# Gated recurrent layer with residual, shared expert and top-two routed experts

A Trainium2 kernel in raw Bass, and a series of changes to it. Each change is traced through the code, then its result is given.

The kernel runs 64 recurrent steps with a residual kept in `acc`, then a shared expert and four routed experts, of which the gate picks two per batch. The expert weights and hidden chunks are split into a high and a low part: ScalarE writes the high part, VectorE the low part (GpSimd for some of the shared expert's chunks), and the tensor engine accumulates the products in PSUM. SyncE streams weight pieces into a ring of three `stage` buffers, from which they are split into two alternating weight buffers. The routed work is cut into five runs of groups, each a `Fori` loop whose bounds come from `starts`; every group passes through eight hidden chunks, and its bank in `zy` alternates with the group number. Counting semaphores such as `l1_done`, `ghi_done`, `glo_done`, `l2_done` and `y_read` order the engines by chunk and by group.

## The inputs

The reference program's inputs, by name, type and shape:

~~~text
x: float32 [64, 64, 256]
cond_1024: float32 [64, 256]
L0_cond_weight: float32 [512, 512]
L0_cond_bias: float32 [512]
L1_cond_gate_w: float32 [768, 4]
L1_cond_gate_b: float32 [4]
L1_cond_time_w: float32 [256, 8]
L1_cond_time_b: float32 [8]
L1_cond_ew1: float32 [4, 256, 1024]
L1_cond_eb1: float32 [4, 1024]
L1_cond_ew2: float32 [4, 1024, 256]
L1_cond_eb2: float32 [4, 256]
L1_cond_sw1: float32 [256, 1024]
L1_cond_sb1: float32 [1024]
L1_cond_sw2: float32 [1024, 256]
L1_cond_sb2: float32 [256]
~~~

## The kernel

This version passes the check below. Parts that the changes do not touch are left out, as marked.

~~~python
from contextlib import ExitStack
import concourse.bass as bass
from concourse import mybir
F32 = mybir.dt.float32
F32R = mybir.dt.float32r
BF16 = mybir.dt.bfloat16
I32 = mybir.dt.int32
ALU = mybir.AluOpType
ACT = mybir.ActivationFunctionType
AX_X = mybir.AxisListType.X
P = 128
B = 64
T = 64
D = 256
K = D // P
E = 4
HID = 1024
NCH = HID // P
GT = 8
NG = T // GT
NS = NG + 1
QT = 4
SLOTS = 8
WIDE = 12
LAST = 10
HEAD = T // 3
PROP = T - 2 * HEAD
EARLY = [0, 5, 10]
IN_RANGE = "a slot holds the number of the one batch that took it, or 0 or 1"
PHASES = [(0, 0, LAST), (1, 0, 6), (1, 6, LAST)]
LOW_LAG = 3
MAXG = (2 * B + (SLOTS - 1) * E + 3) // SLOTS
NSLOT = MAXG * WIDE
PIECE = 512
KEEP = 448
WCOLS = K * HID
RING = 3
ORDER = [E, 0, 3, 1, 2]
RUNS = [(0, 1, T, T), (0, 2, 2 * HEAD, PROP), (HEAD, 1, T, T - HEAD), (0, 1, T, T)]
TOKS = [n * length for _, n, _, length in RUNS]
MASKED_EXPERT, MASKED_STEP = 1, HEAD
PROP_AT = 2 * HEAD
assert PROP == HEAD + 1
RUN_OF = [0, 0, 3, 1, 2]
WEIGHTS_OF = [1, 1, 2, 3, 4]
LOADS = [2, None, 3, 4, None]
NQ = len(RUN_OF)
END = NQ - 1
SHORT = 5
SPLIT, SPLIT_E = 3, 2
assert RUN_OF[SPLIT] == ORDER[SPLIT_E + 1] == MASKED_EXPERT
PER = [SLOTS, SHORT, SLOTS, WIDE, LAST]
PAIR = 2 * WIDE - 1
COLS = [TOKS[e] * p - (PROP if q == SPLIT else 0) for q, (e, p) in enumerate(zip(RUN_OF, PER))]
MANY = 4096
LESS = SLOTS - SHORT
FEWEST = 3
NC, NJ = 7, 8
def over(values, n):
    return [v for v in values if v < B] + [MANY] * (n - sum(v < B for v in values))
GROUP_AT = [over([SLOTS * j - LESS * a for j in range(FEWEST + a // 3, B)], NC) for a in (1, 2, 3)]
# ... lines 62 to 64 left out
NCNT = len(GROUP_AT)
FIRST_RUN = [[-1, 1, 1, 0, 0, 0, FEWEST + 1 - LESS], [1, 0, 0, 0, 0, 0, FEWEST], [1, 0, 0, 1, 0, 0, FEWEST + 1],
             [1, 0, 0, 1, 1, 0, FEWEST + 2], [1, 0, 0, 1, 1, 1, FEWEST + 3]]
START_OF = [[0] * (NCNT + 1), *FIRST_RUN[1:4], FIRST_RUN[0], FIRST_RUN[4]]
COL_OF = [0, 4, 1, 2, 3, 5]
JUMP_AT = [[SLOTS * j for j in range(1, NJ + 1)], over([SLOTS * j for j in range(1, B)], NJ),
           over([PAIR * j for j in range(1, B)], NJ), over([LAST * j for j in range(1, B)], NJ)]
JUMP = [WIDE - SLOTS, WIDE - SLOTS, 1, WIDE - LAST]
CUT_AT = [j * PAIR + WIDE - 1 for j in range(3)]
assert CUT_AT[-1] + PAIR >= B and COLS[SPLIT] <= 512
POS_AT, LIST_AT = 2, 5
C_FIRST = [2, 3, 0, 1]
FIRST_PIECES = [0, 2, 4, 1, 3, 5, 6, 7]
PIECE_AT = {3: [0], 4: [1], 5: [2, 3], 6: [4], 7: [5], GT: [6], GT + 1: [7]}
PUT_OFF = [[], [], [], [0, 1], [2, 3], [4, 5], [6, 7], [8, 9], [10, 11], [12, 13], [14, 15], [16, 17],
           [18, 20], [19, 21], [22], [23]]
X_PARTS = [[0, 1], [2], [3], []]
X_HIGH_AT = {1: [GT, GT + 1], 2: [GT + 2, GT + 3]}
DVE_LOW = {6: 2, 7: 5, 8: SLOTS}
BOUNDS_AT = {9: (1, 2), 10: (3, 4), 11: (5,)}
C_TRI = 0
C_IOTA = C_TRI + B
C_BIDX = C_IOTA + NSLOT
C_EIGHTS = C_BIDX + 1
C_TIE = C_EIGHTS + NCNT * NC
C_CUM = C_TIE + E * E
C_JUMP = C_CUM + (NQ + 1) * (NCNT + 1)
C_BY = C_JUMP + E * NJ
C_CUT = C_BY + E
C_MASK = C_CUT + len(CUT_AT)
C_END = C_MASK + WIDE + 1
S_B1, S_B2, S_GW, S_TW, S_GB, S_TB, S_B0 = 0, 40, 50, 74, 90, 94, 102
S_END = 106
def cond_resid_kernel(nc, x, w0, w_exp, small, consts, out):
    ctx = ExitStack()
    with ctx:
        def sb(name, shape, dt=F32):
            return ctx.enter_context(nc.sbuf_tensor(name, shape, dt))
        def psum(name, shape):
            return ctx.enter_context(nc.psum_tensor(name, shape, F32))
        def sem(name):
            return ctx.enter_context(nc.semaphore(name))
# ... lines 107 to 128 left out
        h_r = sb("h_r", [P, K, B])
        h_b = sb("h_b", [P, 3, K, B], BF16)
        seg = sb("seg", [P, 3, K, B])
        con = sb("con", [P, C_END])
        turn = sb("turn", [P, 2])
        gs = sb("gs", [P, 96])
        w_col, w_bias = gs[:, 0:LAST], gs[:, LAST:2 * LAST]
        bias_z = gs[:, 82:82 + 2 * K]
        silu = con[:, 0:K * B]
        rest = g_f
        cmp_c = h_r[:, 0, 0:NCNT * NC].rearrange("p (e s) -> p e s", s=NC)
        cmp_j = h_r[0:B, 0, 0:E * NJ].rearrange("p (e s) -> p e s", s=NJ)
        ones_f = d_t[:].rearrange("p k b -> p (k b)")
# ... lines 142 to 195 left out
        sel_done, pos_mm, starts_done, pick_done, list_mm, batches_done = (
            sem(n) for n in ("sel_done", "pos_mm", "starts_done", "pick_done", "list_mm", "batches_done"))
        pick_w_done, weight_mm = sem("pick_w_done"), sem("weight_mm")
        dve_math = sem("dve_math")
        gather_done, yw_done, add_done = sem("gather_done"), sem("yw_done"), sem("add_done")
        head_ready, out_ready = sem("head_ready"), sem("out_ready")
        col_done, w_ready, yw_last = sem("col_done"), sem("w_ready"), sem("yw_last")
        NP = 2 * WCOLS // PIECE
        def w_of(i):
            return w_buf[i % 2]
        def kept(part, j, n):
            return w_of(E + 1)[:, part, j * KEEP:j * KEEP + n]
        def chunk_of(j, n, keep):
            if keep:
                return kept(0, j, n), kept(1, j, n)
            return g_hi[:, j % 2, 0:n], g_lo[:, j % 2, 0:n]
        def raw_of(j, n, keep):
            if keep and j % 4 >= 2:
                return stage[:, j % 2, 0:n]
            return g_f[:, j % 2, 0:n]
        def group_bounds(eng, which=range(1, NQ + 1)):
            eng.wait_ge(starts_done, 1)
            return [eng.value_load(starts[0:1, COL_OF[q]:COL_OF[q] + 1], min_val=0, max_val=MAXG) for q in which]
        def y_bank(r):
            return [zy[:, bass.ds(((r + 1) % 2) * K + 2 + k, 1), :].rearrange("p i n -> p (i n)") for k in range(K)]
        def steps_of(q):
            if isinstance(q, int) and q in (0, NS - 1):
                return slice(0, QT) if q == 0 else slice(T - QT, T)
            return bass.ds(q * GT - QT, GT)
        def width(q):
            return (QT if isinstance(q, int) and q in (0, NS - 1) else GT) * B
        def chunk_at(g, i):
            return (g - 1, i + QT) if i < QT else (g, i - QT)
        def first_chunks(i):
            return {QT + 1: [0, 1], QT + 2: [2], QT + 3: [3]}.get(i, [])
        def piece_at(n):
            c = FIRST_PIECES[n] if n < NP else n % NP
            return slice(c * PIECE, (c + 1) * PIECE)
        def pieces_at(j):
            return [[], [0], [1], [2], [3], [4], [5], [6, 7]][j]
        def tokens_of(t, e, b):
            first, n, step, length = RUNS[e]
            v = t[..., first:first + n * length, bass.ds(b, 1)]
            if len(v.shape) == 5:
                v = v.rearrange("p s k (i t) b -> p (s k) i (t b)", i=n)
            else:
                v = v.rearrange("p k (i t) b -> p k i (t b)", i=n)
            return bass.AP(v.tensor, v.offset, [list(v.ap[0]), list(v.ap[1]), [step * B, n], [B, length]])
        def half_of(t, par, b):
            v = t[..., bass.ds(par * PROP_AT, PROP), bass.ds(b, 1)]
            if len(v.shape) == 5:
                return v.rearrange("p s k t b -> p (s k) (t b)")
            return v.rearrange("p k t b -> p k (t b)")
        def slot_cols(q, s):
            n = TOKS[RUN_OF[q]]
            return slice(s * n, COLS[q] if s == PER[q] - 1 else (s + 1) * n)
        def masked_steps(t):
            v = t[:, :, MASKED_STEP:MASKED_STEP + 1]
            return bass.AP(v.tensor, v.offset, [list(v.ap[0]), list(v.ap[1]), [TOKS[MASKED_EXPERT], WIDE]])
        block = ctx.enter_context(nc.Block())
        @block.sync
        def _(sp):
            sp.dma_start(raw_w0[:, K:2 * K], w0[:, K * 2 * D:2 * K * 2 * D].rearrange("p (k n) -> p k n", k=K)).then_inc(s_wh, 16)
            sp.dma_start(acc[:, :, 0:QT], x[:, :, 0:QT]).then_inc(s_x0, 16)
            sp.dma_start(acc[:, :, QT:GT], x[:, :, QT:GT]).then_inc(s_x4, 16)
            sp.dma_start(acc[:, :, GT:T // 2], x[:, :, GT:T // 2]).then_inc(s_x1, 16)
            for n in range(len(ORDER) * NP):
                if n == RING:
                    sp.wait_ge(wx_split, K)
                    sp.wait_ge(wh_split, K)
                    sp.wait_ge(raw_read, 1)
                    sp.dma_start(acc[:, :, T // 2:T], x[:, :, T // 2:T]).then_inc(s_x2, 16)
                    sp.dma_start(con[:], consts).then_inc(s_con, 16)
                if n >= RING:
                    sp.wait_ge(piece_done, n - RING + 1)
                sp.dma_start(stage[:, n % RING], w_exp[ORDER[n // NP], :, piece_at(n)]).then_inc(piece_in[n % RING], 16)
            sp.wait_ge(head_ready, 1)
            sp.dma_start(out[:, :, 0:HEAD], acc[:, :, 0:HEAD]).then_inc(s_out, 16)
            for k in range(K):
                sp.wait_ge(out_ready, k + 1)
                sp.dma_start(out[:, k, HEAD:T], acc[:, k, HEAD:T]).then_inc(s_out, 16)
            sp.wait_ge(s_out, 16 * (1 + K))
        @block.gpsimd
        def _(pool):
            def x_low(s):
                pool.tensor_tensor(x_hl[:, 1, :, bass.ds(s, 1), :], acc[:, :, bass.ds(s, 1), :],
                                   x_hl[:, 0, :, bass.ds(s, 1), :].bitcast(F32), ALU.subtract).then_inc(xs_done, 1)
            def split_x(s, own):
                pool.tensor_copy(x_hl[:, 0, :, bass.ds(s, 1), :], acc[:, :, bass.ds(s, 1), :]).then_inc(xs_hi, 1)
                pool.wait_ge(xs_hi, own)
                x_low(s)
# ... lines 287 to 295 left out
            def head_sum(s):
                a = acc[:, :, s, :]
                pool.wait_ge(h3_done, s + 2)
                pool.tensor_tensor(a, a, h_f[:, 1 - s % 2], ALU.add).then_inc(x1_sum, 1)
            def head_low(s):
                pool.wait_ge(x1a_hi, s + 1)
                pool.tensor_tensor(x_hl[:, 1, :, s, :], acc[:, :, s, :], x_hl[:, 0, :, s, :].bitcast(F32),
                                   ALU.subtract).then_inc(x1_done, 1)
            def add_seg(s, nth):
                a = acc[:, :, bass.ds(s, 1), :].rearrange("p k t b -> p k (t b)")
                sg = seg[:, bass.ds((s * 3 + 2) // 64, 1)].rearrange("p s k b -> p (s k) b")
                pool.wait_ge(seg_done, nth)
                pool.tensor_tensor(sg, sg, a, ALU.add).then_inc(seg_done, 1)
# ... lines 309 to 383 left out
        def first_z(a):
            return hp[a][:, 0:2 * K * B].rearrange("p (k t b) -> p k t b", k=K, t=2)
        def z_of(s, i, buf, a):
            if isinstance(s, int) and s < 2:
                return first_z(a)[:, :, s]
            return zb[:, buf, a, :, i % QT, :]
        @block.scalar
        def _(act):
            def seed(buf, done):
                act.activation(zy[:, 2 * buf:2 * buf + 2].rearrange("p a (m n) -> p (a m) n", m=K),
                               bias_z.unsqueeze(2).to_broadcast([P, 2 * K, QT * B]), ACT.Copy).then_inc(done, 1)
            def seed_next(a):
                act.activation(zb[:, 0, a, :, 2:QT].rearrange("p m t b -> p m (t b)"),
                               bias_z[:, a * K:(a + 1) * K].unsqueeze(2).to_broadcast([P, K, (QT - 2) * B]), ACT.Copy).then_inc(seeded_next, 1)
            def seed_half(buf, a, done):
                act.activation(zy[:, 2 * buf + a].rearrange("p (m n) -> p m n", m=K),
                               bias_z[:, a * K:(a + 1) * K].unsqueeze(2).to_broadcast([P, K, QT * B]), ACT.Copy).then_inc(done, 1)
# ... lines 401 to 409 left out
            def gelu_chunk(g, j, e, n, very_first=False, keep=False):
                c = g * NCH + j
                act.wait_ge(l1_done, c + 1)
                if not very_first:
                    act.wait_ge(glo_done, c - 3 if keep and j >= 2 else c - 1)
                act.activation(raw_of(j, n, keep), hp[j % 2][:, 0:n], ACT.Gelu_apprx_tanh,
                               bias=par[:, S_B1 + e * NCH + j:S_B1 + e * NCH + j + 1]).then_inc(gelu_done, 1)
                act.wait_ge(gelu_done, c + 1)
                if keep:
                    act.wait_ge(l2_done, c - NCH + 1)
                elif not very_first:
                    act.wait_ge(l2_done, c - 1)
                act.activation(chunk_of(j, n, keep)[0], raw_of(j, n, keep), ACT.Copy).then_inc(ghi_done, 1)
            def x_high(t):
                act.activation(x_hl[:, 0, :, t, :], acc[:, :, t, :], ACT.Copy).then_inc(xa_hi, 1)
            def piece_high(n):
                act.wait_ge(piece_in[n % RING], 16 * (n // RING + 1))
                act.activation(w_of(n // NP)[:, 0, piece_at(n)], stage[:, n % RING], ACT.Copy).then_inc(piece_hi, 1)
# ... lines 428 to 431 left out
            act.wait_ge(s_first, 16)
            act.activation(uc[:, 0], h_f[:, 0], ACT.Tanh, scale=0.5).then_inc(silu_t, 1)
            act.wait_ge(opened, 1)
            act.activation(hp[1][:, 0:2 * K * B].rearrange("p (k n) -> p k n", k=K),
                           par[:, S_B0 + K:S_B0 + 2 * K].unsqueeze(2).to_broadcast([P, K, 2 * B]), ACT.Copy).then_inc(seeded_first, 1)
            act.wait_ge(s_wh, 16)
            for k in range(K):
                act.activation(wh[:, 0, k], raw_w0[:, K + k], ACT.Copy).then_inc(wh_first, 1)
            act.wait_ge(bias_ready, 1)
            act.wait_ge(opened, 2)
            seed_next(1)
            for k in range(K):
                act.wait_ge(wh_rest, k + 1)
                act.activation(wh[:, 1, k], rest[:, k], ACT.Copy).then_inc(wh_mid, 1)
            for i in range(GT):
                tanh(i, i, i // QT)
                if i == 0:
                    seed_next(0)
                    act.wait_ge(s_wx, 16)
                    for k in range(K):
                        act.activation(wx[:, 0, k], raw_w0[:, k], ACT.Copy).then_inc(wx_hi, 1)
                if i == 1:
                    act.wait_ge(s_x4, 16)
                    act.activation(x_hl[:, 0, :, QT:GT], acc[:, :, QT:GT], ACT.Copy).then_inc(x4_hi, 1)
                    act.wait_ge(opened, 3)
                    seed_half(1, 0, seeded_next)
# ... lines 458 to 462 left out
                if i:
                    act.wait_ge(x1_sum, i)
                    act.activation(x_hl[:, 0, :, i - 1, :], acc[:, :, i - 1, :], ACT.Copy).then_inc(x1a_hi, 1)
                for n in PIECE_AT.get(i, []):
                    piece_high(n)
# ... lines 468 to 489 left out
            for c in range(T - QT, NS * NCH):
                if c == T - QT + 1:
                    act.wait_ge(nmax_done, 1)
                    act.activation(ex, logit, ACT.Exp, bias=nmax).then_inc(exp_done, 1)
                gelu_chunk(c // NCH, c % NCH, E, width(c // NCH))
            sv = [0] + group_bounds(act)
            for q in range(NQ):
                e = RUN_OF[q]
                n = COLS[q]
                with act.Fori(sv[q], sv[q + 1]) as r:
# ... lines 500 to 502 left out
                    elif q < END:
# ... lines 504 to 506 left out
                        with act.Else():
                            for j in range(NCH):
                                gelu_chunk(r + NS, j, e, n)
                                if pieces_at(j) == [0]:
                                    act.wait_ge(l2_done, (r + NS) * NCH)
                                for m in pieces_at(j):
                                    piece_high(LOADS[q] * NP + m)
                    else:
                        for j in range(NCH):
                            if j == 2:
                                act.wait_ge(piece_done, len(ORDER) * NP)
                            gelu_chunk(r + NS, j, e, n, keep=True)
            n = TOKS[RUN_OF[END]]
            act.wait_ge(w_ready, 1)
            for i in range(1, len(PHASES)):
                k, a, b = PHASES[i]
                if i < len(PHASES) - 1:
                    act.wait_ge(part_done, (sv[NQ] + NS) * 2)
                else:
                    act.wait_ge(l2_done, (sv[NQ] + NS) * NCH)
                for s in range(a, b):
                    c = slice(s * n, (s + 1) * n)
                    bank = y_rest if i == 2 else zy[:, bass.ds((sv[NQ] % 2) * K + 2 + k, 1), :].rearrange("p i n -> p (i n)")
                    act.activation(y_w[:, k, c], bank[:, c], ACT.Identity, bias=w_bias[:, s:s + 1],
                                   scale=w_col[:, s:s + 1]).then_inc(yw_last, 1)
        @block.vector
        def _(dve):
            count = [0]
            def link(ins):
                count[0] += 1
                ins.then_inc(dve_math, 1)
                dve.wait_ge(dve_math, count[0])
            def split_lo(g, j, n, keep=False):
                c = g * NCH + j
                hi, lo = chunk_of(j, n, keep)
                dve.wait_ge(ghi_done, c + 1)
                dve.tensor_tensor(lo, raw_of(j, n, keep), hi.bitcast(F32), ALU.subtract).then_inc(glo_done, 1)
            def piece_low(n):
                w = w_of(n // NP)
                dve.wait_ge(piece_hi, n + 1)
                dve.tensor_tensor(w[:, 1, piece_at(n)], stage[:, n % RING], w[:, 0, piece_at(n)].bitcast(F32),
                                  ALU.subtract).then_inc(piece_done, 1)
# ... lines 549 to 556 left out
            def cell(s, i, first=False):
# ... lines 558 to 562 left out
                dve.scalar_tensor_tensor(out=d_t[:], in0=uc[:, 0], scalar=1.0, in1=d_t[:],
                                         op0=ALU.add, op1=ALU.mult).then_inc(q_done, 1)
                dve.wait_ge(q_done, s + 1)
                dve.scalar_tensor_tensor(out=h_b[:, 0], in0=d_t[:], scalar=0.5, in1=uc[:, 1],
                                         op0=ALU.mult, op1=ALU.add).then_inc(h1_done, 1)
                if not first:
                    dve.wait_ge(x1_sum, s - 1)
                dve.scalar_tensor_tensor(out=h_f[:, 1 - i % 2], in0=d_t[:], scalar=0.5, in1=uc[:, 1],
                                         op0=ALU.mult, op1=ALU.add).then_inc(h_done, 1)
                split_state(s, h_f[:, 1 - i % 2])
            def shared_out(g, y):
                dve.wait_ge(l2_done, (g + 1) * NCH)
                dve.wait_ge(x1_done, T if isinstance(g, int) and g == NS - 1 else g * GT + QT)
                for k in range(K):
                    a = acc[:, k, steps_of(g), :].rearrange("p t b -> p (t b)")
                    last = dve.scalar_tensor_tensor(out=a, in0=y[k][:, 0:width(g)], scalar=par[:, S_B2 + E * K + k:S_B2 + E * K + k + 1],
                                                    in1=a, op0=ALU.add, op1=ALU.add)
                last.then_inc(y_read, 1)
            dve.memset(gs[:, 65:66], 0.0).then_inc(warm_ready, 1)
            dve.wait_ge(s_first, 16)
            dve.tensor_scalar(bias_z[:, 0:K], par[:, S_B0:S_B0 + K], 1.0, None, ALU.add)
            dve.tensor_copy(bias_z[:, K:2 * K], par[:, S_B0 + K:S_B0 + 2 * K]).then_inc(bias_ready, 1)
            dve.wait_ge(opened, 1)
            dve.tensor_scalar(hp[0][:, 0:2 * K * B].rearrange("p (k n) -> p k n", k=K),
                              par[:, S_B0:S_B0 + K].unsqueeze(2).to_broadcast([P, K, 2 * B]), 1.0, None, ALU.add).then_inc(seeded_first, 1)
            for state in (h_done, h1_done, h2_done, hr_done, h3_done):
                dve.sem_inc(state, 1)
            dve.sem_inc(xs_done, QT)
            dve.wait_ge(silu_t, 1)
            link(dve.scalar_tensor_tensor(out=uc[:, 1], in0=uc[:, 0], scalar=1.0, in1=h_f[:, 0], op0=ALU.add, op1=ALU.mult))
            dve.tensor_scalar(silu, uc[:, 1], 0.5, None, ALU.mult).then_inc(silu_done, 1)
            for k in range(K):
                dve.wait_ge(wh_first, k + 1)
# ... lines 596 to 599 left out
            for i in range(GT):
# ... lines 601 to 604 left out
                if i == K:
                    dve.wait_ge(x4_hi, 1)
                    dve.tensor_tensor(x_hl[:, 1, :, QT:GT].rearrange("p k t b -> p k (t b)"),
                                      acc[:, :, QT:GT].rearrange("p k t b -> p k (t b)"),
                                      x_hl[:, 0, :, QT:GT].rearrange("p k t b -> p k (t b)").bitcast(F32), ALU.subtract).then_inc(x4_done, 1)
                if i == 1:
                    dve.wait_ge(mod_mm, 1)
# ... lines 612 to 643 left out
            def gate_means():
# ... lines 645 to 649 left out
                link(dve.tensor_scalar(agg[:, 0], agg[:, 0], 1.0 / T, None, ALU.mult))
                dve.tensor_scalar(agg[:, 1:3], agg[:, 1:3], 1.0 / (HEAD + PROP), None, ALU.mult).then_inc(agg_done, 1)
            def gate_logits():
                dve.wait_ge(gate_mm, 1)
# ... lines 654 to 656 left out
                link(dve.tensor_reduce(nmax, logit, AX_X, ALU.max))
                dve.tensor_scalar(nmax, nmax, -1.0, None, ALU.mult).then_inc(nmax_done, 1)
            def gate_choice():
                dve.wait_ge(exp_done, 1)
# ... lines 661 to 670 left out
                link(dve.tensor_reduce(rank, rank4, AX_X, ALU.add))
                dve.tensor_scalar(sel, rank, 1.5, None, ALU.is_lt).then_inc(sel_done, 1)
                dve.wait_ge(sel_done, 1)
                link(dve.tensor_tensor(wsel, sel, score, ALU.mult))
# ... lines 675 to 678 left out
            def gate_slots():
# ... lines 680 to 683 left out
                                       con[:, C_EIGHTS:C_EIGHTS + NCNT * NC].rearrange("p (e s) -> p e s", s=NC), ALU.is_gt))
                dve.memset(ngr[:, NCNT:NCNT + 1], 1.0)
                link(dve.tensor_reduce(ngr[:, 0:NCNT], cmp_c, AX_X, ALU.add))
                link(dve.tensor_tensor(cum, ngr.unsqueeze(1).to_broadcast([P, NQ + 1, NCNT + 1]),
                                       con[:, C_CUM:C_CUM + (NQ + 1) * (NCNT + 1)].rearrange("p (q j) -> p q j", q=NQ + 1), ALU.mult))
                link(dve.tensor_reduce(start_f, cum, AX_X, ALU.add))
                dve.tensor_copy(starts, start_f).then_inc(starts_done, 1)
                pos = gp[0:B, E:2 * E]
                jump = con[0:B, C_JUMP:C_JUMP + E * NJ].rearrange("p (e s) -> p e s", s=NJ)
                dve.tensor_scalar(more, iota[:, 1:1 + NJ], full[0:B], 0.0, ALU.subtract, ALU.max)
                link(dve.tensor_tensor(cut3, pos[:, SPLIT_E:SPLIT_E + 1].to_broadcast([B, len(CUT_AT)]),
                                       con[0:B, C_CUT:C_CUT + len(CUT_AT)], ALU.is_equal))
                link(dve.scalar_tensor_tensor(out=jump[:, 0], in0=more, scalar=-float(LESS), in1=jump[:, 0],
                                              op0=ALU.mult, op1=ALU.add))
                link(dve.tensor_tensor(cmp_j, pos.unsqueeze(2).to_broadcast([B, E, NJ]), jump, ALU.is_ge))
                dve.tensor_reduce(cut, cut3, AX_X, ALU.add)
                link(dve.tensor_reduce(before, cmp_j, AX_X, ALU.add))
                dve.tensor_scalar(past, before[:, 0:1], full[0:B], 0.0, ALU.subtract, ALU.max)
                dve.tensor_scalar(cut, cut, 2.0 * MANY, WIDE - 2.0 * MANY, ALU.mult, ALU.add)
                link(dve.tensor_scalar(gslot, start_f[0:B, 0:E], float(WIDE), float(MANY), ALU.mult, ALU.add))
                link(dve.tensor_tensor(before, before, con[0:B, C_BY:C_BY + E], ALU.mult))
                dve.scalar_tensor_tensor(out=before[:, 0:1], in0=past, scalar=float(LESS), in1=before[:, 0:1],
                                         op0=ALU.mult, op1=ALU.add)
                link(dve.scalar_tensor_tensor(out=gslot, in0=sel, scalar=-float(MANY), in1=gslot, op0=ALU.mult, op1=ALU.add))
                link(dve.tensor_tensor(gslot, gslot, gp[0:B, E:2 * E], ALU.add))
                link(dve.tensor_tensor(gslot, gslot, before, ALU.add))
                dve.tensor_tensor(gslot2, gslot[:, SPLIT_E:SPLIT_E + 1], cut, ALU.add)
                link(dve.tensor_scalar(pick, iota, gslot[:, 0:1], None, ALU.is_equal))
                for q in range(1, E):
                    link(dve.scalar_tensor_tensor(out=pick, in0=iota, scalar=gslot[:, q:q + 1], in1=pick,
# ... lines 714 to 716 left out
            def gate_weights():
                link(dve.tensor_scalar(pick_w, iota, gslot[:, 0:1], wsel[:, 0:1], ALU.is_equal, ALU.mult))
                for q in range(1, E):
                    link(dve.tensor_scalar(cmp_w, iota, gslot[:, q:q + 1], wsel[:, q:q + 1], ALU.is_equal, ALU.mult))
                    link(dve.tensor_tensor(pick_w, pick_w, cmp_w, ALU.add))
                link(dve.tensor_scalar(cmp_w, iota, gslot2, wsel[:, SPLIT_E:SPLIT_E + 1], ALU.is_equal, ALU.mult))
                dve.tensor_tensor(pick_w, pick_w, cmp_w, ALU.add).then_inc(pick_w_done, 1)
            def gather_first():
                n = TOKS[RUN_OF[0]]
                bs = nc.values_load_multi_w_load_instructions(slot_b[0:1, WIDE:WIDE + SLOTS], engines=(mybir.EngineType.DVE,), min_val=0, max_val=B - 1,
                                                                  skip_runtime_bounds_check_because=IN_RANGE)[1]
                at = 0
                for j, upto in DVE_LOW.items():
                    for s in range(at, upto):
                        dst = xg[:, 0, :, :, s * n:(s + 1) * n].rearrange("p s k (a n) -> p (s k) a n", a=RUNS[RUN_OF[0]][1])
                        last = dve.tensor_copy(dst, tokens_of(x_hl, RUN_OF[0], bs[s]))
                    if upto == SLOTS:
                        last.then_inc(gather_done, 1)
                    at, c = upto, T - QT + j
                    dve.wait_ge(glo_done, c)
                    split_lo(c // NCH, c % NCH, width(c // NCH))
            dve.wait_ge(s_con, 16)
# ... lines 739 to 746 left out
                              lists[0:1, 0:NSLOT].rearrange("p (a n) -> p a n", n=2), parity, ALU.max).then_inc(batches_done, 1)
            dve.wait_ge(batches_done, 1)
            gather_first()
            shared_out(NS - 2, yp)
            gate_weights()
            sv = [0] + group_bounds(dve)
            def weigh_phase(r, q, i):
                e, n = RUN_OF[q], TOKS[RUN_OF[q]]
                k, a, b = PHASES[i]
                bank = y_rest if i == 2 else y_bank(r)[k]
                dve.scalar_tensor_tensor(
                    out=y_w[:, k, a * n:b * n].rearrange("p (s n) -> p s n", n=n),
                    in0=bank[:, a * n:b * n].rearrange("p (s n) -> p s n", n=n),
                    scalar=par[:, S_B2 + e * K + k:S_B2 + e * K + k + 1],
                    in1=slot_w[:, bass.ds(r * WIDE + a, b - a)].unsqueeze(2).to_broadcast([P, b - a, n]),
                    op0=ALU.add, op1=ALU.mult).then_inc(yw_done, 1)
            def weigh(r, q):
                e, n, per = RUN_OF[q], TOKS[RUN_OF[q]], PER[q] - (q == SPLIT)
                dve.wait_ge(l2_done, (r + NS + 1) * NCH)
                dve.wait_ge(add_done, (r + 1) * WIDE + 1)
                if q == END:
                    for i in range(len(PHASES)):
                        weigh_phase(r, q, i)
                else:
                    ws = slot_w[:, bass.ds(r * WIDE, per)].unsqueeze(2).to_broadcast([P, per, n])
                    for k in range(K):
                        b2 = par[:, S_B2 + e * K + k:S_B2 + e * K + k + 1]
                        last = dve.scalar_tensor_tensor(
                            out=y_w[:, k, 0:per * n].rearrange("p (s n) -> p s n", n=n),
                            in0=y_bank(r)[k][:, 0:per * n].rearrange("p (s n) -> p s n", n=n),
                            scalar=b2, in1=ws, op0=ALU.add, op1=ALU.mult)
                        if q == SPLIT:
                            last = dve.scalar_tensor_tensor(
                                out=y_w[:, k, per * n:COLS[q]], in0=y_bank(r)[k][:, per * n:COLS[q]], scalar=b2,
                                in1=slot_w[:, bass.ds(r * WIDE + per, 1)].to_broadcast([P, COLS[q] - per * n]),
                                op0=ALU.add, op1=ALU.mult)
                        last.then_inc(yw_done, k + 1)
                dve.wait_ge(yw_done, (r + 1) * len(PHASES))
                if q == SPLIT:
                    keep = con[:, C_MASK:C_END][:, bass.ds((r - sv[q]) % 2, WIDE)]
                    dve.tensor_tensor(masked_steps(y_w), masked_steps(y_w), keep.unsqueeze(1).to_broadcast([P, K, WIDE]),
                                      ALU.mult).then_inc(y_read, 1)
                else:
                    dve.sem_inc(y_read, 1)
            def order_add(done, s):
                dve.wait_ge(add_done, done + (s if s < 2 else s - 1))
            def batches(at, n):
                return nc.values_load_multi_w_load_instructions(slot_b[0:1, bass.ds(at, n)], engines=(mybir.EngineType.DVE,), min_val=0, max_val=B - 1,
                                                                  skip_runtime_bounds_check_because=IN_RANGE)[1]
            def add_slots(r, q, slots):
                group = r - 1
                e = RUN_OF[q]
                bs = batches(r * WIDE + slots[0], len(slots))
                for s, b in zip(slots, bs):
                    if s == 0:
                        dve.wait_ge(y_read, r + NS)
                    order_add(r * WIDE + 1, s)
                    src = y_w[:, :, slot_cols(q, s)]
                    if q == SPLIT and s == WIDE - 1:
                        dst = half_of(acc, (group - sv[q]) % 2, b)
                    else:
                        dst = tokens_of(acc, e, b)
                        src = src.rearrange("p k (a n) -> p k a n", a=RUNS[e][1])
                    dve.tensor_tensor(dst, dst, src, ALU.add).then_inc(add_done, 1 if s < PER[q] - 1 else WIDE - s)
            def slots_at(q, per, i):
                cuts = [min((3 if q == END else 2) * c, per) for c in range(NCH)]
                return list(range(cuts[i], cuts[i + 1])) if i + 1 < len(cuts) else []
            def finish_last(r, q, bs):
                e, n = RUN_OF[q], TOKS[RUN_OF[q]]
                dve.wait_ge(add_done, (r + 1) * WIDE + 1)
                dve.tensor_copy(w_col, slot_w[:, bass.ds(r * WIDE, LAST)]).then_inc(col_done, 1)
                dve.wait_ge(col_done, 1)
                dve.tensor_scalar(w_bias, w_col, par[:, S_B2 + e * K + 1:S_B2 + e * K + 2], None, ALU.mult).then_inc(w_ready, 1)
                for i, (k, a, b) in enumerate(PHASES):
                    if i == 0:
                        dve.wait_ge(part_done, (r + NS) * 2 + 1)
                        weigh_phase(r, q, i)
                        dve.wait_ge(yw_done, r * len(PHASES) + 1)
                    for s in range(a, b):
                        if i:
                            dve.wait_ge(yw_last, s + 1)
                        if s or k == 0:
                            order_add((r + 1 + k) * WIDE + 1, s)
                        dst = tokens_of(acc[:, k:k + 1], e, bs[s])
                        src = y_w[:, k:k + 1, s * n:(s + 1) * n].rearrange("p k (a n) -> p k a n", a=RUNS[e][1])
                        dve.tensor_tensor(dst, dst, src, ALU.add).then_inc(add_done, 1 if s < LAST - 1 else WIDE - s)
                    if b == LAST:
                        dve.wait_ge(add_done, (r + 2 + k) * WIDE + 1)
                        dve.sem_inc(out_ready, 1)
            n0 = COLS[0]
            dve.wait_ge(glo_done, NS * NCH)
            split_lo(NS, 0, n0)
            shared_out(NS - 1, y_last)
            dve.wait_ge(y_read, NS)
            dve.sem_inc(add_done, WIDE + 1)
            split_lo(NS, 1, n0)
# ... lines 843 to 845 left out
            for q in range(NQ):
                n = COLS[q]
                keep = q == END
                with dve.Fori(sv[q], sv[q + 1]) as r:
# ... lines 850 to 854 left out
                    with dve.Else():
                        for j in range(2, NCH):
                            split_lo(r + NS, j, n, keep)
                            i = j - 2 if q == END else j - 3
                            if q and i >= 0 and slots_at(q, PER[q - 1], i):
                                add_slots(r, q - 1, slots_at(q, PER[q - 1], i))
                            if q == END and j == NCH - 2:
                                dve.wait_ge(add_done, (r + 1) * WIDE + 1)
                                dve.sem_inc(head_ready, 1)
                            if LOADS[q] is not None:
                                for m in (pieces_at(1) if j == 2 else []) + pieces_at(j):
                                    piece_low(LOADS[q] * NP + m)
                    with dve.If(r + 1 < sv[q + 1]):
# ... lines 868 to 881 left out
        def _(pe):
            def mm(out_, lhsT, rhs, start, stop=False):
                return pe.matmul(out_, lhsT=lhsT, rhs=rhs, start=start, stop=stop, skip_group_check=True)
            def x_part(s, buf, m):
                c = slice(m * P, (m + 1) * P)
                o = zb[:, buf, m // 2, m % 2].rearrange("p t b -> p (t b)")
                for k in range(K):
# ... lines 889 to 892 left out
                    mm(o, wx[:, 0, k, c], lo, False)
            def x_next(w, part, ms):
                for m in ms:
                    o = zb[:, 1, m // 2, m % 2].rearrange("p t b -> p (t b)")
                    for k in range(K):
                        mm(o, wx[:, w, k, m * P:(m + 1) * P], x_hl[:, part, k, QT:GT, :], False)
# ... lines 899 to 918 left out
            def h_part(s, i, buf):
# ... lines 920 to 928 left out
                last.then_inc(z_done, 1)
            def layer1(g, j, w, src, n, very_first=False):
                c = g * NCH + j
                if not very_first:
# ... lines 933 to 940 left out
            def layer2(g, j, w, y, n):
                c = g * NCH + j
                pe.wait_ge(ghi_done, c + 1)
                for m in range(K):
                    o = WCOLS + j * D + m * P
                    mm(y[m][:, 0:n], w[:, 0, o:o + P], g_hi[:, j % 2, 0:n], j == 0)
                    mm(y[m][:, 0:n], w[:, 1, o:o + P], g_hi[:, j % 2, 0:n], False)
                pe.wait_ge(glo_done, c + 1)
                for m in range(K):
                    o = WCOLS + j * D + m * P
                    last = mm(y[m][:, 0:n], w[:, 0, o:o + P], g_lo[:, j % 2, 0:n], False, j == NCH - 1)
                    if j == NCH - 1 and m == 0:
                        last.then_inc(part_done, 2)
                last.then_inc(l2_done, 1)
            def phase_hi(i, j, w, y, n):
                k, a, b = PHASES[i]
                o = WCOLS + j * D + k * P
                c = slice(a * n // LAST, b * n // LAST)
                for part in range(2):
                    mm(y[i][:, c], w[:, part, o:o + P], kept(0, j, n)[:, c], j + part == 0)
            def phase_lo(i, j, w, y, n):
                k, a, b = PHASES[i]
                o = WCOLS + j * D + k * P
                c = slice(a * n // LAST, b * n // LAST)
                return mm(y[i][:, c], w[:, 0, o:o + P], kept(1, j, n)[:, c], False, j == NCH - 1)
            def group_src(g):
                return lambda part, k: x_hl[:, part, k, steps_of(g), :]
# ... lines 968 to 974 left out
            def steps(g, last_group=False):
                head = g if isinstance(g, int) and g < 2 else None
                for i in range(GT):
# ... lines 978 to 1040 left out
                    else:
                        if i == QT + 2 and head != 0:
                            pe.wait_ge(y_read, g)
                        layer2(g, i - QT - 2, w_of(0), y0, width(g))
            steps(0)
# ... lines 1046 to 1050 left out
            for c in range(T - QT, NS * NCH):
# ... lines 1052 to 1057 left out
                if j == POS_AT:
                    pe.wait_ge(sel_done, 1)
                    mm(gp[:, 2 * E:3 * E], ones_f[0:B], sel, True, True)
                    mm(gp[0:B, E:2 * E], con[0:B, C_TRI:C_TRI + B], sel, False, True).then_inc(pos_mm, 1)
                q = (c - 2) // NCH
                layer2(q, (c - 2) % NCH, w_of(0), y_last if q == NS - 1 else y0, width(q))
# ... lines 1064 to 1071 left out
                if j == LIST_AT:
                    pe.wait_ge(pick_done, 1)
                    mm(lists[0:1, 0:NSLOT], con[0:B, C_BIDX:C_BIDX + 1], pick, True, True).then_inc(list_mm, 1)
            def src_of(r, n):
                return lambda part, k: xg[:, bass.ds(r % 2, 1), part, k, 0:n].rearrange("p i n -> p (i n)")
# ... lines 1077 to 1084 left out
            def turnover_halves(r, i, n, w, y, more):
# ... lines 1086 to 1096 left out
                for j in range(NCH - LOW_LAG, NCH):
                    pe.wait_ge(glo_done, (r + NS) * NCH + j + 1)
                    last = phase_lo(0, j, w, y, n)
                last.then_inc(part_done, 1)
                for j in range(NCH):
                    if j >= 2:
                        phase_hi(1, j, w, y, n)
                    last = phase_lo(1, j, w, y, n)
                last.then_inc(part_done, 1)
                pe.wait_ge(y_read, r + NS)
                for j in range(NCH):
                    phase_hi(2, j, w, y, n)
                    phase_lo(2, j, w, y, n).then_inc(l2_done, 1)
            n0 = COLS[0]
            turnover(-1, 1, width(NS - 1), w_of(0), y_last, 0, n0, w_of(1))
            pe.wait_ge(pick_w_done, 1)
            mm(lists[:, NSLOT:2 * NSLOT], ones_f[0:B], pick_w, True, True).then_inc(weight_mm, 1)
            for q in range(NQ):
                n = COLS[q]
                i = WEIGHTS_OF[q]
                w = w_of(i)
                with pe.Fori(sv[q], sv[q + 1]) as r:
                    y = y_bank(r) + [y_rest]
                    for j in range(2, NCH):
                        layer1(r + NS, j, w, src_of(r, n), n)
                        if j == 2:
                            pe.wait_ge(y_read, r + NS - 1)
                            pe.wait_ge(piece_done, (i + 1) * NP)
                        if q < END:
                            layer2(r + NS, j - 2, w, y, n)
                        else:
                            pe.wait_ge(ghi_done, (r + NS) * NCH + j - 1)
                            phase_hi(0, j - 2, w, y, n)
                            if j >= LOW_LAG:
                                pe.wait_ge(glo_done, (r + NS) * NCH + j - LOW_LAG + 1)
                                phase_lo(0, j - LOW_LAG, w, y, n)
                    with pe.If(r + 1 < sv[q + 1]):
                        if q < END:
# ... lines 1135 to 1142 left out
def kernel(**inputs):
# ... lines 1144 to 1146 left out
    def rows(a, n):
        a = np.asarray(a)
        return np.ascontiguousarray(a.reshape(n, P, -1).transpose(1, 0, 2).reshape(P, -1))
# ... lines 1150 to 1178 left out
    for name, a in (("x", x), ("w0", w0), ("w_exp", w_exp), ("small", small), ("consts", consts)):
        a = np.ascontiguousarray(a)
        arrays[f"in_{name}"] = a
        args.append(nc.dram_tensor(f"in_{name}", a.shape, mybir.dt.from_np(a.dtype), kind="ExternalInput").ap())
    args.append(nc.dram_tensor("out_y", (P, K, T, B), F32, kind="ExternalOutput").ap())
# ... lines 1184 to 1188 left out
~~~

## The check

Each version is built for the chip and then run in the instruction-level simulator with its race detector on. The run must end, and the outputs must be finite and agree with the reference within bounds. A version can fail by a data race (a PSUM bank conflict among them), a semaphore race, a deadlock, NaN or inf, wrong values, a read of memory that it has not written, or a refusal by the build. The simulator fills memory that was never written with NaN and refuses most reads of bytes that still belong to an earlier tile.

## Change 1, to the kernel above

~~~diff
--- before.py
+++ after.py
@@ -199,7 +199,7 @@
         dve_math = sem("dve_math")
         gather_done, yw_done, add_done = sem("gather_done"), sem("yw_done"), sem("add_done")
         head_ready, out_ready = sem("head_ready"), sem("out_ready")
-        col_done, w_ready, yw_last = sem("col_done"), sem("w_ready"), sem("yw_last")
+        col_done, w_ready, yw_last, y_seeded = sem("col_done"), sem("w_ready"), sem("yw_last"), sem("y_seeded")
         NP = 2 * WCOLS // PIECE
         def w_of(i):
             return w_buf[i % 2]
@@ -512,23 +512,22 @@
                                 for m in pieces_at(j):
                                     piece_high(LOADS[q] * NP + m)
                     else:
+                        b2 = par[:, S_B2 + e * K:S_B2 + e * K + 1]
+                        act.wait_ge(y_read, r + NS - 1)
+                        act.activation(y_bank(r)[0][:, 0:n], b2.to_broadcast([P, n]), ACT.Copy).then_inc(y_seeded, 1)
                         for j in range(NCH):
                             if j == 2:
                                 act.wait_ge(piece_done, len(ORDER) * NP)
                             gelu_chunk(r + NS, j, e, n, keep=True)
             n = TOKS[RUN_OF[END]]
             act.wait_ge(w_ready, 1)
-            for i in range(1, len(PHASES)):
-                k, a, b = PHASES[i]
-                if i < len(PHASES) - 1:
-                    act.wait_ge(part_done, (sv[NQ] + NS) * 2)
-                else:
-                    act.wait_ge(l2_done, (sv[NQ] + NS) * NCH)
-                for s in range(a, b):
-                    c = slice(s * n, (s + 1) * n)
-                    bank = y_rest if i == 2 else zy[:, bass.ds((sv[NQ] % 2) * K + 2 + k, 1), :].rearrange("p i n -> p (i n)")
-                    act.activation(y_w[:, k, c], bank[:, c], ACT.Identity, bias=w_bias[:, s:s + 1],
-                                   scale=w_col[:, s:s + 1]).then_inc(yw_last, 1)
+            k, a, b = PHASES[1]
+            bank = zy[:, bass.ds((sv[NQ] % 2) * K + 2 + k, 1), :].rearrange("p i n -> p (i n)")
+            act.wait_ge(part_done, (sv[NQ] + NS) * 2)
+            for s in range(a, b):
+                c = slice(s * n, (s + 1) * n)
+                act.activation(y_w[:, k, c], bank[:, c], ACT.Identity, bias=w_bias[:, s:s + 1],
+                               scale=w_col[:, s:s + 1]).then_inc(yw_last, 1)
         @block.vector
         def _(dve):
             count = [0]
@@ -757,7 +756,7 @@
                 dve.scalar_tensor_tensor(
                     out=y_w[:, k, a * n:b * n].rearrange("p (s n) -> p s n", n=n),
                     in0=bank[:, a * n:b * n].rearrange("p (s n) -> p s n", n=n),
-                    scalar=par[:, S_B2 + e * K + k:S_B2 + e * K + k + 1],
+                    scalar=0.0 if i == 0 else par[:, S_B2 + e * K + k:S_B2 + e * K + k + 1],
                     in1=slot_w[:, bass.ds(r * WIDE + a, b - a)].unsqueeze(2).to_broadcast([P, b - a, n]),
                     op0=ALU.add, op1=ALU.mult).then_inc(yw_done, 1)
             def weigh(r, q):
@@ -809,7 +808,7 @@
                         src = src.rearrange("p k (a n) -> p k a n", a=RUNS[e][1])
                     dve.tensor_tensor(dst, dst, src, ALU.add).then_inc(add_done, 1 if s < PER[q] - 1 else WIDE - s)
             def slots_at(q, per, i):
-                cuts = [min((3 if q == END else 2) * c, per) for c in range(NCH)]
+                cuts = [min((4 if q == END else 2) * c, per) for c in range(NCH)]
                 return list(range(cuts[i], cuts[i + 1])) if i + 1 < len(cuts) else []
             def finish_last(r, q, bs):
                 e, n = RUN_OF[q], TOKS[RUN_OF[q]]
@@ -820,16 +819,23 @@
                 for i, (k, a, b) in enumerate(PHASES):
                     if i == 0:
                         dve.wait_ge(part_done, (r + NS) * 2 + 1)
+                    if i == 2:
+                        dve.wait_ge(l2_done, (r + NS + 1) * NCH)
                         weigh_phase(r, q, i)
                         dve.wait_ge(yw_done, r * len(PHASES) + 1)
                     for s in range(a, b):
-                        if i:
+                        if i == 1:
                             dve.wait_ge(yw_last, s + 1)
                         if s or k == 0:
                             order_add((r + 1 + k) * WIDE + 1, s)
                         dst = tokens_of(acc[:, k:k + 1], e, bs[s])
-                        src = y_w[:, k:k + 1, s * n:(s + 1) * n].rearrange("p k (a n) -> p k a n", a=RUNS[e][1])
-                        dve.tensor_tensor(dst, dst, src, ALU.add).then_inc(add_done, 1 if s < LAST - 1 else WIDE - s)
+                        if i == 0:
+                            src = y_bank(r)[k][:, s * n:(s + 1) * n].rearrange("p (k a n) -> p k a n", k=1, a=RUNS[e][1])
+                            add = dve.scalar_tensor_tensor(out=dst, in0=src, scalar=w_col[:, s:s + 1], in1=dst, op0=ALU.mult, op1=ALU.add)
+                        else:
+                            src = y_w[:, k:k + 1, s * n:(s + 1) * n].rearrange("p k (a n) -> p k a n", a=RUNS[e][1])
+                            add = dve.tensor_tensor(dst, dst, src, ALU.add)
+                        add.then_inc(add_done, 1 if s < LAST - 1 else WIDE - s)
                     if b == LAST:
                         dve.wait_ge(add_done, (r + 2 + k) * WIDE + 1)
                         dve.sem_inc(out_ready, 1)
@@ -858,7 +864,7 @@
                             i = j - 2 if q == END else j - 3
                             if q and i >= 0 and slots_at(q, PER[q - 1], i):
                                 add_slots(r, q - 1, slots_at(q, PER[q - 1], i))
-                            if q == END and j == NCH - 2:
+                            if q == END and j == 4:
                                 dve.wait_ge(add_done, (r + 1) * WIDE + 1)
                                 dve.sem_inc(head_ready, 1)
                             if LOADS[q] is not None:
@@ -957,7 +963,7 @@
                 o = WCOLS + j * D + k * P
                 c = slice(a * n // LAST, b * n // LAST)
                 for part in range(2):
-                    mm(y[i][:, c], w[:, part, o:o + P], kept(0, j, n)[:, c], j + part == 0)
+                    mm(y[i][:, c], w[:, part, o:o + P], kept(0, j, n)[:, c], i > 0 and j + part == 0)
             def phase_lo(i, j, w, y, n):
                 k, a, b = PHASES[i]
                 o = WCOLS + j * D + k * P
~~~

The last expert's phase 0 bank is seeded with its bias by ScalarE and accumulated without a start flag, while `finish_last` adds phase 0 straight from PSUM and takes over phase 2. Two things are to be checked: whether every column `0:n` of `y_bank(r)[0]` has its written-bit set when `phase_hi` first adds there, and whether the seed lands after the bank's last reader and before that matmul.

`y_bank(r)` picks its banks by `((r + 1) % 2)`, so group `r - 2` used the same bank 0. `COLS` is 512, 320, 512, 506, 430. The last four `FIRST_RUN` rows end in `FEWEST` up to `FEWEST + 3` and each adds one more count, so runs 2, 3 and 4 have at least one group each. For a group of the last run, `r - 2` lies in run 2, 3 or 4. There `layer2` opened 512 or 506 columns with `j == 0`, or `phase_hi` covered the same 430. ScalarE writes leave the bits alone (the Trainium skill, "PSUM — Partial Sum Buffer"), so all of `0:n` is set and the matmul adds.

`y_read` is `NS` before the loops and rises once per `weigh`, after its `yw_done` wait. `r + NS - 1` therefore means group `r - 2` has been read. The seed precedes chunk 0 in ScalarE's strict FIFO queue, and that chunk's copy raises `ghi_done` to `(r + NS) * NCH + 1`, which the tensor engine awaits before `phase_hi`.

`weigh_phase` passes 0.0 for phase 0 and `finish_last` multiplies by `w_col` alone, so the bias enters once.

Verdict: it passes the check.

Result: the version passed the check.

## Change 2, to the kernel above

~~~diff
--- before.py
+++ after.py
@@ -700,7 +700,6 @@
                 link(dve.tensor_reduce(before, cmp_j, AX_X, ALU.add))
                 dve.tensor_scalar(past, before[:, 0:1], full[0:B], 0.0, ALU.subtract, ALU.max)
                 dve.tensor_scalar(cut, cut, 2.0 * MANY, WIDE - 2.0 * MANY, ALU.mult, ALU.add)
-                link(dve.tensor_scalar(gslot, start_f[0:B, 0:E], float(WIDE), float(MANY), ALU.mult, ALU.add))
                 link(dve.tensor_tensor(before, before, con[0:B, C_BY:C_BY + E], ALU.mult))
                 dve.scalar_tensor_tensor(out=before[:, 0:1], in0=past, scalar=float(LESS), in1=before[:, 0:1],
                                          op0=ALU.mult, op1=ALU.add)
~~~

The linked `tensor_scalar` that computes `gslot` from `start_f` is removed from `gate_slots`. Two things are to be checked: whether the remaining `link` calls order the writes of `past`, `cut` and `before` ahead of their readers, and whether `gslot` holds the group start plus `MANY` when the `scalar_tensor_tensor` with `sel` reads it.

`link` raises `dve_math` and waits for it, so it covers what stands ahead of it in VectorE's strict FIFO queue. `past` and `cut` are written unlinked; the next line is `link(dve.tensor_tensor(before, before, ...))`, which completes them before `in0=past` and `gslot2` read them. The unlinked update of `before[:, 0:1]` has two links behind it before it is added to `gslot`. One pair has lost its wait: `past` reads `before[:, 0:1]`, and that `tensor_tensor` overwrites it with only the `cut` update between. The queue takes the read first and no value changes; whether the race detector would report the pair is left open here.

The removed line wrote `gslot` from `start_f` alone, as start times 12 plus 4096. From the `link` that makes `start_f` onwards all lines up to the next use are printed, and none writes `gslot`. That use is `in0=sel, scalar=-float(MANY), in1=gslot`, which takes `gslot` as input and output. It reads `E` columns on 64 rows that were never filled: a read of unwritten memory.

Verdict: it reads memory that it has not written, or goes out of bounds.

Result: the version read memory that it had not written, or went out of bounds.

~~~text
RuntimeError: Attempt to read data for sbuf tensor gs (id: 24) accessed memory that's uninitialized
~~~

## Change 3, to the kernel above

~~~diff
--- before.py
+++ after.py
@@ -132,7 +132,8 @@
         con = sb("con", [P, C_END])
         turn = sb("turn", [P, 2])
         gs = sb("gs", [P, 96])
-        w_col, w_bias = gs[:, 0:LAST], gs[:, LAST:2 * LAST]
+        w_col = gs[:, 0:LAST]
+        w_bias = gs[:, 60:60 + K * LAST].rearrange("p (k s) -> p k s", k=K)
         bias_z = gs[:, 82:82 + 2 * K]
         silu = con[:, 0:K * B]
         rest = g_f
@@ -203,6 +204,8 @@
         NP = 2 * WCOLS // PIECE
         def w_of(i):
             return w_buf[i % 2]
+        def half(a, b):
+            return (a + b) // 2
         def kept(part, j, n):
             return w_of(E + 1)[:, part, j * KEEP:j * KEEP + n]
         def chunk_of(j, n, keep):
@@ -517,17 +520,16 @@
                                 act.wait_ge(piece_done, len(ORDER) * NP)
                             gelu_chunk(r + NS, j, e, n, keep=True)
             n = TOKS[RUN_OF[END]]
-            act.wait_ge(w_ready, 1)
-            for i in range(1, len(PHASES)):
-                k, a, b = PHASES[i]
+            act.wait_ge(w_ready, K)
+            for i, (k, a, b) in enumerate(PHASES):
                 if i < len(PHASES) - 1:
-                    act.wait_ge(part_done, (sv[NQ] + NS) * 2)
+                    act.wait_ge(part_done, (sv[NQ] + NS) * 2 - 1 + i)
                 else:
                     act.wait_ge(l2_done, (sv[NQ] + NS) * NCH)
-                for s in range(a, b):
+                for s in range(half(a, b), b):
                     c = slice(s * n, (s + 1) * n)
                     bank = y_rest if i == 2 else zy[:, bass.ds((sv[NQ] % 2) * K + 2 + k, 1), :].rearrange("p i n -> p (i n)")
-                    act.activation(y_w[:, k, c], bank[:, c], ACT.Identity, bias=w_bias[:, s:s + 1],
+                    act.activation(y_w[:, k, c], bank[:, c], ACT.Identity, bias=w_bias[:, k, s:s + 1],
                                    scale=w_col[:, s:s + 1]).then_inc(yw_last, 1)
         @block.vector
         def _(dve):
@@ -750,9 +752,10 @@
             shared_out(NS - 2, yp)
             gate_weights()
             sv = [0] + group_bounds(dve)
-            def weigh_phase(r, q, i):
+            def weigh_phase(r, q, i, upto=None):
                 e, n = RUN_OF[q], TOKS[RUN_OF[q]]
                 k, a, b = PHASES[i]
+                b = upto or b
                 bank = y_rest if i == 2 else y_bank(r)[k]
                 dve.scalar_tensor_tensor(
                     out=y_w[:, k, a * n:b * n].rearrange("p (s n) -> p s n", n=n),
@@ -809,22 +812,28 @@
                         src = src.rearrange("p k (a n) -> p k a n", a=RUNS[e][1])
                     dve.tensor_tensor(dst, dst, src, ALU.add).then_inc(add_done, 1 if s < PER[q] - 1 else WIDE - s)
             def slots_at(q, per, i):
-                cuts = [min((3 if q == END else 2) * c, per) for c in range(NCH)]
+                cuts = [min((4 if q == END else 2) * c, per) for c in range(NCH)]
                 return list(range(cuts[i], cuts[i + 1])) if i + 1 < len(cuts) else []
             def finish_last(r, q, bs):
                 e, n = RUN_OF[q], TOKS[RUN_OF[q]]
                 dve.wait_ge(add_done, (r + 1) * WIDE + 1)
                 dve.tensor_copy(w_col, slot_w[:, bass.ds(r * WIDE, LAST)]).then_inc(col_done, 1)
                 dve.wait_ge(col_done, 1)
-                dve.tensor_scalar(w_bias, w_col, par[:, S_B2 + e * K + 1:S_B2 + e * K + 2], None, ALU.mult).then_inc(w_ready, 1)
+                for k in range(K):
+                    dve.tensor_scalar(w_bias[:, k], w_col, par[:, S_B2 + e * K + k:S_B2 + e * K + k + 1], None, ALU.mult).then_inc(w_ready, 1)
+                by_act = 0
                 for i, (k, a, b) in enumerate(PHASES):
-                    if i == 0:
-                        dve.wait_ge(part_done, (r + NS) * 2 + 1)
-                        weigh_phase(r, q, i)
-                        dve.wait_ge(yw_done, r * len(PHASES) + 1)
+                    cut = half(a, b)
+                    if i < len(PHASES) - 1:
+                        dve.wait_ge(part_done, (r + NS) * 2 + 1 + i)
+                    else:
+                        dve.wait_ge(l2_done, (r + NS + 1) * NCH)
+                    weigh_phase(r, q, i, cut)
+                    dve.wait_ge(yw_done, r * len(PHASES) + 1 + i)
                     for s in range(a, b):
-                        if i:
-                            dve.wait_ge(yw_last, s + 1)
+                        if s >= cut:
+                            by_act += 1
+                            dve.wait_ge(yw_last, by_act)
                         if s or k == 0:
                             order_add((r + 1 + k) * WIDE + 1, s)
                         dst = tokens_of(acc[:, k:k + 1], e, bs[s])
@@ -858,7 +867,7 @@
                             i = j - 2 if q == END else j - 3
                             if q and i >= 0 and slots_at(q, PER[q - 1], i):
                                 add_slots(r, q - 1, slots_at(q, PER[q - 1], i))
-                            if q == END and j == NCH - 2:
+                            if q == END and j == 4:
                                 dve.wait_ge(add_done, (r + 1) * WIDE + 1)
                                 dve.sem_inc(head_ready, 1)
                             if LOADS[q] is not None:
~~~

Every phase of the last group is divided between ScalarE and VectorE, `w_bias` grows to both halves at columns 60 to 79 of `gs`, and `head_ready` rises earlier. Two things are to be checked: whether those columns of `gs` hold nothing still needed when `w_bias` is written, and whether `part_done`, `l2_done`, `yw_done` and `yw_last` order each phase's matmuls, weighing and adds.

`w_bias` takes `K * LAST`, or 20, columns from 60, which are 60 to 79. `w_col` holds 0 to 9 and `bias_z` starts at 82, so neither is touched. Column 65 is cleared by VectorE's first instruction, long before `finish_last`. This place does not decide.

For the last group `r` is `sv[NQ] - 1`. In phase 0 VectorE waits for `part_done` at `(r + NS) * 2 + 1`, and ScalarE at `(sv[NQ] + NS) * 2 - 1`: the same number. ScalarE's `w_ready` of `K` rises before `weigh_phase`. Then `weigh_phase(r, q, 0, 5)` reads columns 0 to 214 of `y_bank(r)[0]` while ScalarE reads 215 to 429 of that same bank, since `sv[NQ] % 2` equals `(r + 1) % 2`. `yw_done` and `yw_last` are awaited here only by VectorE, after its own read.

Both reads span 128 partitions of one bank with no order between them. The Trainium skill, "PSUM — Partial Sum Buffer", counts two reading engines as a collision that corrupts data. Phases 1 and 2 share their banks likewise, but phase 0's count is reached first.

Verdict: it fails with a data race.

Result: the version failed with a data race.

~~~text
PsumBankConflict: PSUM bank conflict (core 0): Activation READ(zy) and the earlier DVE READ(zy) both use PSUM bank 2, partitions 0-31, and nothing orders them: the earlier instruction is DVE instruction #933 and engine Activation is only synchronized with DVE instructions through #932. Two engines may not access one 2048-byte PSUM bank within the same 32-partition quadrant at the same time, reads included and whether or not their bytes overlap (here partitions 0-127 on DVE and 0-127 on Activation): the bank is one single-ported RAM per partition and the hardware does not arbitrate. On trn2 the NEFF runs to completion and NRT reports TRAINIUM_NC_ERROR_TYPE_PSUM_COLLISION (NRT_EXEC_COMPLETED_WITH_ERR, code 1004), a colliding read can return corrupted data and a colliding Activation or DVE write is mostly dropped; measured for every pairing of a PE write, an Activation read or write and a DVE read or write in one block, clean across quadrants and across banks. Order the two with a semaphore wait, or put them on different banks. (neuron-cc's scheduler fences such pairs, in a pass concourse does not run; Tile serializes the accesses to each PSUM bank.)
[cut]
~~~
